# A change to a kernel

A Trainium2 kernel in raw Bass. Each change is traced through the code before it is run; then its result is given, and at the end why.

## The inputs

From the reference program:

~~~python
kernel_name = 'mk_seq_preln_d2_jaxref_r8_526a00'
~~~

The reference program's inputs, by name, type and shape:

~~~text
L0_attn_x: float32 [8, 256, 256]
L0_attn_weight_qkv: float32 [3072, 256]
L0_attn_weight_proj: float32 [256, 2048]
L0_ffn_weight: float32 [256, 256]
L0_ffn_bias: float32 [256]
L0_ffn_ln_gamma: float32 [256]
L0_ffn_ln_beta: float32 [256]
L1_attn_W_in: float32 [768, 256]
L1_attn_b_in: float32 [768]
L1_attn_W_out: float32 [256, 256]
L1_attn_b_out: float32 [256]
L1_ffn_wq_gate: int32 [704, 256]
L1_ffn_s_gate: float32 [704]
L1_ffn_wq_up: int32 [704, 256]
L1_ffn_s_up: float32 [704]
L1_ffn_wq_down: int32 [256, 704]
L1_ffn_s_down: float32 [256]
~~~

## The kernel

This version passes the check below. Parts that the changes do not touch are left out, as marked.

~~~python
from contextlib import ExitStack
import numpy as np
import concourse.bass as bass
from concourse import mybir
F32 = mybir.dt.float32
F32R = mybir.dt.float32r
I32 = mybir.dt.int32
ALU = mybir.AluOpType
ACT = mybir.ActivationFunctionType
AX = mybir.AxisListType
P = 128
NB = 8
S = 256
D = 256
# ... lines 15 to 19 left out
J = NH // 2
HEADS_PER_GROUP = NH // NG
H = 64
# ... lines 23 to 25 left out
HID = 704
ZERO_POINT = 128.0
HT = -(-HID // P)
HLAST = HID - (HT - 1) * P
# ... lines 30 to 32 left out
def build(nc, x_in, wk_in, wv_in, wq_in, wp_in, wt_in, gb_in, bias_in, bin_in, win_in, wout_in, wgu_in, sgu_in,
          wd_in, rope_in, out):
    with ExitStack() as ctx:
        def sb(name, shape, dt=F32):
            return ctx.enter_context(nc.sbuf_tensor(name, shape, dt))
        def sem(name):
            return ctx.enter_context(nc.semaphore(name))
# ... lines 40 to 47 left out
        raw = sb("raw", [P, NRAW, CH])
# ... lines 49 to 75 left out
        hT = [room.rearrange("p (a s) -> p a s", a=2) for room in
# ... lines 77 to 86 left out
        raw_gu, raw_d = rawf[:, 2560:2560 + 4 * HID], rawf[:, 2560 + 4 * HID:2560 + 4 * HID + HT * D]
# ... lines 88 to 106 left out
        gate = flat_prob[:, 0:512]
        k_square = gate.rearrange("p (t d) -> p t d", t=ST)
        hidden = [rawf[:, 512 * (i + 1):512 * (i + 2)] for i in range(2)]
# ... lines 110 to 112 left out
        l_moments = sb("linear_moments", [P, ST, 2])
# ... lines 114 to 125 left out
        s_gu = sb("s_gu", [P, 2, HT])
        s_shifted = sb("s_gu_shifted", [P, 2, HT])
# ... lines 128 to 135 left out
        t_moments = sb("ternary_moments", [P, ST, 2])
# ... lines 137 to 141 left out
        bank = [ctx.enter_context(nc.psum_tensor(f"bank{i}", [P, 512], F32)) for i in range(8)]
        bM, bQ, bS0, bS1, bT0, bT1, bO, bY = bank
# ... lines 144 to 152 left out
        s_mo = sem("ln_moments")
# ... lines 154 to 162 left out
        s_vp = sem("v_in_psum")
# ... lines 164 to 180 left out
        s_ohi = sem("o_hi")
        s_olo = sem("o_lo")
# ... lines 183 to 187 left out
        s_zero = sem("zero_point_subtracted")
        s_lwhi = sem("late_layers_weights_hi")
        s_gwlo = sem("gated_weights_split")
        s_dwlo = sem("down_weights_split")
        s_los = sem("lo_parts_summed")
# ... lines 193 to 205 left out
        s_fb = sem("ternary_bias_added")
# ... lines 207 to 210 left out
        s_fp = sem("ternary_out_in_psum")
        s_fa = sem("ternary_added")
# ... lines 213 to 251 left out
        s_gn = sem("gated_xn_ready")
# ... lines 253 to 255 left out
        s_gg = sem("gate_in_psum")
        s_gu_ = sem("up_in_psum")
        s_gs = sem("gate_ready")
        s_gh = sem("hidden_ready")
        s_ghh = sem("hidden_hi")
        s_ghl = sem("hidden_lo")
        s_gd = sem("down_in_psum")
# ... lines 263 to 268 stand in the diff
        out_v = out.rearrange("b (t p) d -> b p t d", p=P)
        EARLY = ["k", ("q", 0)]
        LATE = ["v", ("q", 1), ("p", 0), ("q", 2), ("p", 1), ("q", 3), ("p", 2), ("p", 3)]
# ... lines 272 to 281 left out
        def piece(src, room, first, last, rows=P):
# ... lines 283 to 286 left out
        down_room = [down[:, a].rearrange("p i n -> p (i n)") for a in range(2)]
        LAYER_WEIGHTS = [
# ... lines 289 to 294 left out
        IN0, IN1, GU0, OUT, GU1, DOWN0, DOWN1 = range(7)
# ... lines 296 to 303 left out
        def wait_apart(eng, semaphore, value):
            eng.wait_ge(semaphore, value)
            if not isinstance(value, int):
                eng.sem_inc(s_carrier, 1)
# ... lines 308 to 313 left out
        def f32(ap):
            return ap.bitcast(F32)
        block = ctx.enter_context(nc.Block())
        @block.sync
        def _(sp):
# ... lines 319 to 329 left out
            for dst, src in ((biases, bias_in), (b_in, bin_in), (gamma_beta, gb_in), (s_gu, sgu_in), (rope, rope_in)):
                sp.dma_start(dst[:], src).then_inc(s_tab, 16)
# ... lines 332 to 335 left out
            for e in range(2):
                rows = wout_in[:, 0:D].rearrange("(i e) n -> e i n", e=2)[e]
# ... lines 338 to 352 left out
        def _(pool):
# ... lines 354 to 376 left out
            def ternary_bias(n):
                wait_apart(pool, s_fn, n + 1)
                add_row(n, 0).then_inc(s_fb, 1)
# ... lines 380 to 395 left out
            def linear_scale(n):
# ... lines 397 to 417 left out
            def normalise(n, j):
                wait_apart(pool, s_ri, J * n + j + 1)
                for r, (a, b) in enumerate(((0, P), (P, 3 * P))):
                    m = pool.tensor_scalar(prob[:, j % 2, 0, a:b], prob[:, j % 2, 0, a:b], rowinv[:, j % 2, r:r + 1], None, ALU.mult)
                m.then_inc(s_pn0, 1)
            def late_lo(i):
# ... lines 424 to 427 left out
                pool.tensor_tensor(lo, raw[:, n % NRAW, :], f32(hi), ALU.subtract).then_inc(s_wpool, 1)
            def gated_weights_lo(n, part):
                src, (high, low), _ = LAYER_WEIGHTS[n]
                at = slice(part * HID // 2, (part + 1) * HID // 2)
                pool.wait_ge(s_lwhi, n + 1)
                pool.tensor_tensor(low[:, at], src[:, at], f32(high[:, at]), ALU.subtract).then_inc(s_gwlo, 1)
            def in_weights_lo(n):
                src, (high, low), _ = LAYER_WEIGHTS[n]
                pool.wait_ge(s_lwhi, n + 1)
# ... lines 437 to 465 left out
            normalise(0, 0)
            normalise(0, 1)
# ... lines 468 to 471 left out
                batch(n, False)
            batch(NB - 1, True)
# ... lines 474 to 486 stand in the diff
                k_inverse(n)
                q_rotate(n)
                if n == 0:
# ... lines 490 to 495 stand in the diff
                xs = x[:, bass.ds(ST * b, ST), :]
                wait_apart(pool, s_gsc, b + 1)
                pool.tensor_tensor(xs, xs, scaled[q][:, :, :], ALU.add).then_inc(s_ga, 1)
            pool.sem_inc(s_ga, 2)
            def gated(m, first, last):
# ... lines 501 to 506 stand in the diff
                    inv_std(NB + 2 * m + 3)
            gated(0, True, False)
# ... lines 509 to 511 left out
        def mm3(pe, out, lhs, rhs, first, last, passes=PASSES):
            for i, (a, b) in enumerate(passes):
                m = pe.matmul(out, lhs(a), rhs(b), start=first and i == 0, stop=last and i == len(passes) - 1,
# ... lines 515 to 517 left out
        def _(pe):
# ... lines 519 to 523 left out
            def x_transpose(n):
                pe.wait_ge(s_xn, n + 1)
                if not (isinstance(n, int) and n == 0):
                    pe.wait_ge(*((s_ctc, 1) if isinstance(n, int) and n == 1 else (s_fa, n - 1)))
# ... lines 528 to 539 left out
            def v_project(n, t):
# ... lines 541 to 547 left out
                m.then_inc(s_vp, 1)
# ... lines 549 to 558 left out
            def scores(n, j):
# ... lines 560 to 562 left out
                first = isinstance(n, int) and n == 0 and j == 0
# ... lines 564 to 585 left out
            def attend(n, j):
# ... lines 587 to 616 left out
            def batch(n, last):
                for j in range(J):
                    p_transpose(n, j)
                    first = isinstance(n, int) and n == 0 and j == 0
# ... lines 621 to 643 left out
                    if isinstance(n, int) and n == 0 and j == 3:
                        linear_constants()
                    if j == 5 and last:
# ... lines 647 to 655 stand in the diff
                if not last:
                    v_project(n + 1, 0)
                else:
                    linear_kv(1, 0)
# ... lines 660 to 663 left out
            def ternary(n, out):
# ... lines 665 to 672 left out
                m.then_inc(s_fp, 1)
# ... lines 674 to 681 left out
            def linear_transpose(n):
                pe.wait_ge(s_ln, n + 1)
                if n == 0:
                    pe.wait_ge(s_fa, NB - 1)
# ... lines 686 to 689 left out
            def linear_kv(n, t):
# ... lines 691 to 704 left out
            def linear_q(n):
# ... lines 706 to 745 left out
            def linear(n):
# ... lines 747 to 757 left out
                if n == NB - 2:
                    pe.wait_ge(s_los, 4)
                    pe.wait_ge(s_lAc, n)
                    pe.matmul(bO[:, 8:12], ones[:, :], lo_sums[:, :], start=True, stop=True).then_inc(s_lop, 1)
# ... lines 762 to 765 left out
            bG, bU, bD = (bS0, bT0), (bS1, bT1), (bQ, bO)
            def gated_transpose(b):
                pe.wait_ge(s_gn, b + 1)
# ... lines 769 to 773 left out
            def gate_and_up(m, i, weight_parts):
# ... lines 775 to 781 left out
                if i == HT - 1:
                    wait_apart(pe, s_gh, u - 1)
                    for k in range(KT):
                        mm = mm3(pe, bG[i % 2][:, :], lambda a: gate_up_last[a][:, k].rearrange("p g n -> p (g n)"),
                                 lambda a: xT4[:, m, a, k, :], k == 0, k == KT - 1, PASSES[:1 + weight_parts])
                    mm.then_inc(s_gg, 1)
                    return
                for g, (bank_of, done) in enumerate(((bG, s_gg), (bU, s_gu_))):
                    if not (isinstance(m, int) and m == 0 and i < 2):
                        wait_apart(pe, s_gh, u - 1)
                    for k in range(KT):
# ... lines 793 to 808 stand in the diff
                        at = b * S + t * P
                        if i == HT - 1:
                            mm = mm3(pe, bD[b][:, t * D:(t + 1) * D], lambda a: hT[i % 3][:, 0, at:at + P],
                                     lambda a: down[:, a, i, :], False, True, ((0, 0), (0, 1))[:weight_parts])
                        else:
                            mm = mm3(pe, bD[b][:, t * D:(t + 1) * D], lambda a: hT[i % 3][:, a, at:at + P],
# ... lines 815 to 853 left out
            def rest(weight_parts):
                gate_and_up(0, 0, weight_parts)
                linear_sum(NB - 1)
                gate_and_up(0, 1, weight_parts)
                linear_out(NB - 1)
                gated(0, True, False, weight_parts)
# ... lines 860 to 867 stand in the diff
                rest(2)
            with pe.Else():
                rest(1)
        @block.scalar
        def _(act):
            def hi(out, src, waits, done):
                act.wait_ge(*waits)
                act.activation(out, src, ACT.Copy).then_inc(done, 1)
            def early(i):
                n = CHUNKS.index(EARLY[i])
                act.wait_ge(s_raw[n], 16)
                act.activation(chunk_parts(EARLY[i])[1][0], raw[:, n % NRAW, :], ACT.Copy).then_inc(s_whi, 1)
            def late_hi(i):
                n = CHUNKS.index(LATE[i])
                act.wait_ge(s_raw[n], 16)
                act.activation(chunk_parts(LATE[i])[1][0], raw[:, n % NRAW, :], ACT.Copy).then_inc(s_wph, 1)
# ... lines 884 to 895 left out
            def o_hi(n, j):
                hi(oT[:, j % 2, 0], bO[:, :], (s_op, J * n + j + 1), s_ohi)
            def exps(n, j):
                t = J * n + j
                act.wait_ge(s_nm, t + 1)
                for i in range(2):
                    for r, (a, b) in enumerate(((0, P), (P, 3 * P))):
                        m = act.activation(prob[:, j % 2, i, a:b], prob[:, j % 2, i, a:b], ACT.Exp, scale=SCALE,
                                           bias=negmax[:, 2 * i + r:2 * i + r + 1],
                                           accum_out=rowsum[:, 2 * i + r:2 * i + r + 1])
                m.then_inc(s_ex, 1)
# ... lines 907 to 912 stand in the diff
                        act.wait_ge(s_rawt, 16)
                        act.activation(abs_w, raw_t, ACT.Abs, accum_out=abs_sum[:, 0:1]).then_inc(s_abs, 1)
                    if j == 0:
# ... lines 916 to 920 left out
                    if j == 2 and not (isinstance(n, int) and n == 0):
                        ternary_hi(n - 1)
                    if j == 4:
                        linear_x_hi(0, 0) if last else x_hi(n + 1)
                    if isinstance(n, int) and n == 0:
                        if j == 2:
                            constants_by_feature()
# ... lines 928 to 963 stand in the diff
                src, (high, _), _ = LAYER_WEIGHTS[n]
                if n in (GU0, GU1):
                    act.wait_ge(s_zero, INTS.index(n) + 1)
                else:
                    act.wait_ge(s_rawl[LANDED[n][0]], LANDED[n][1])
                if n in (DOWN0, DOWN1):
                    act.activation(high, src.bitcast(I32), ACT.Copy, bias=-ZERO_POINT).then_inc(s_lwhi, 1)
                elif n in (IN0, IN1):
                    for some, hi in zip(by_pairs(src), by_halves(high)):
                        m = act.activation(hi, some, ACT.Copy)
                    m.then_inc(s_lwhi, 1)
                else:
                    act.activation(high, src, ACT.Copy).then_inc(s_lwhi, 1)
            def sum_lo(n):
# ... lines 978 to 987 stand in the diff
                for k in range(KT):
                    m = act.activation(z[:, k * S:(k + 1) * S], ternary_bank(n)[:, k * S:(k + 1) * S], ACT.Identity,
                                       bias=gamma_beta[:, 1, k:k + 1], scale=gamma_beta[:, 0, k:k + 1])
                m.then_inc(s_fz, 1)
                act.wait_ge(s_fz, n + 1)
                act.activation(zT[:, 0].rearrange("p k s -> p (k s)"), z, ACT.Copy).then_inc(s_fhi, 1)
            def linear_x_hi(n, q):
                hi(xTs[q][:, 0].rearrange("p k s -> p (k s)"), bM[:, :], (s_lT, n + 1), s_lhi)
            def gated_x_hi(b, m=0, q=None):
                q = b if q is None else q
                act.wait_ge(s_gT, b + 1)
                act.activation(xT4[:, m, 0, :, q * S:(q + 1) * S], bM[:, :].rearrange("p (k s) -> p k s", k=KT),
                               ACT.Copy).then_inc(s_ghi, 1)
            def linear_residual(n):
                act.wait_ge(s_ln, n + 1)
                for t in range(ST):
                    xs = x[:, bass.ds(ST * n + t, 1), :].rearrange("p o d -> p (o d)")
                    m = act.activation(xs, xs, ACT.Identity, bias=l_scale[:, 1, ST * n + t:ST * n + t + 1],
                                       scale=l_scale[:, 0, ST * n + t:ST * n + t + 1])
                m.then_inc(s_lres1, 1)
# ... lines 1008 to 1022 left out
            def constants():
                act.wait_ge(s_ctp, 1)
                act.activation(rope[:, :, :, 1, :], bM[:, :].rearrange("p (f t s) -> p f t s", f=2, t=ST), ACT.Copy).then_inc(s_ctc, 1)
            bKV = ((bS0, bS1), (bT0, bT1))
            def linear_k(n, t):
                out = bKV[n % 2][t]
                act.wait_ge(s_kvp, ST * n + t + 1)
                act.activation(k_sb[n % 2][:, t, :], out[:, 0:D], ACT.Copy).then_inc(s_lke, 1)
                if n > 0 and t == 0:
                    act.wait_ge(s_lkb, n)
                m = act.activation(k_square[:, t, :], out[:, 0:D], ACT.Square, accum_out=k_norm[:, t:t + 1])
                if t == ST - 1:
                    m.then_inc(s_lsq, 1)
            def linear_q(n):
                act.wait_ge(s_qTp, n + 1)
                if n == 0:
                    act.wait_ge(s_qbias, 1)
                if n > 1:
                    act.wait_ge(s_lylo, n - 1)
                act.activation(q_sb[n % 2][:, 1, :], bQ[:, S:2 * S], ACT.Identity, bias=q_bias[:, 1:2]).then_inc(s_lqe, 1)
            def linear_y(n):
# ... lines 1044 to 1046 left out
                act.activation(A_sb[:, :], bO[:, 0:2], ACT.Copy).then_inc(s_lAc, 1)
# ... lines 1048 to 1051 left out
                for e in range(2):
                    act.activation(yT[:, 0, e, :], q_sb[n % 2][:, e, :], ACT.Copy, scale=A_sb[:, e:e + 1]).then_inc(s_lyhi, 1)
            def linear(n):
# ... lines 1055 to 1060 left out
                linear_q(n)
                if n == NB - 1:
                    gated_x_hi(1)
                if n < NB - 2:
                    linear_residual(n + 2)
                if n == 1:
                    for i in (DOWN0, DOWN1):
# ... lines 1068 to 1094 stand in the diff
            x_hi(0)
            early(1)
            late_hi(0)
# ... lines 1098 to 1103 left out
            exps(0, 0)
# ... lines 1105 to 1107 left out
            exps(0, 1)
            batch(0, False)
            act.wait_ge(s_tab, 16 * 6)
# ... lines 1111 to 1122 stand in the diff
            gated(NB // 2 - 1, False, True)
        @block.vector
        def _(dve):
            def x_tile(b, t):
                return x[:, bass.ds(ST * b + t, 1), :].rearrange("p o d -> p (o d)")
            def ln_moments(call, b):
                for t in range(ST):
                    m = dve.bn_stats(stats[:, t, :], x_tile(b, t))
                m.then_inc(s_st, 1)
                wait_apart(dve, s_st, call + 1)
                for t in range(ST):
                    m = dve.bn_aggr(moments[:, t, :], stats[:, t, :])
                m.then_inc(s_mo, 1)
# ... lines 1136 to 1142 left out
            def lo(out, src, hi, waits, done):
                dve.wait_ge(*waits)
                dve.tensor_tensor(out, src, f32(hi), ALU.subtract).then_inc(done, 1)
            def early(i):
                n = CHUNKS.index(EARLY[i])
                hi, low = chunk_parts(EARLY[i])[1]
# ... lines 1149 to 1165 left out
            def pT_lo(n, j, part):
                pT, src = ((pT0, bT0[:, :]), (pT1, bT1[:, 0:2 * P]))[part]
                lo(pT[:, 1], src, pT[:, 0], (s_pThi, 2 * (J * n + j) + part + 1), s_pTlo)
            def o_lo(n, j):
                lo(oT[:, j % 2, 1], bO[:, :], oT[:, j % 2, 0], (s_ohi, J * n + j + 1), s_olo)
            def row_max(n, j):
# ... lines 1172 to 1175 left out
                dve.tensor_tensor(prob[:, j % 2, :, 0:P], halves[:, :, 0], diagonal, ALU.add).then_inc(s_sc, 1)
# ... lines 1177 to 1189 left out
                dve.tensor_scalar(negmax[:, :], rowmax[:, :], -SCALE, None, ALU.mult).then_inc(s_nm, 1)
            def normalise(n, j):
                t = J * n + j
                dve.wait_ge(s_ex, t + 1)
                dve.reciprocal(rowinv[:, j % 2, :], rowsum[:, :]).then_inc(s_ri, 1)
                dve.wait_ge(s_ri, t + 1)
                for r, (a, b) in enumerate(((0, P), (P, 3 * P))):
                    m = dve.tensor_scalar(prob[:, j % 2, 1, a:b], prob[:, j % 2, 1, a:b],
                                          rowinv[:, j % 2, 2 + r:3 + r], None, ALU.mult)
                m.then_inc(s_pn1, 1)
            def add_y(n):
                dve.wait_ge(s_yp, n + 1)
                xs = x[:, bass.ds(ST * n, ST), :].rearrange("p t d -> p (t d)")
                dve.tensor_tensor(xs, bY[:, :], xs, ALU.add).then_inc(s_ya, 1)
            def batch(n, last):
                for j in range(J):
# ... lines 1206 to 1222 left out
                    if j == 4:
                        linear_x_lo(0, 0) if last else x_lo(n + 1)
                    if j == 0 and not (isinstance(n, int) and n == 0):
                        ternary_moments(n - 1)
                    if j == 2 and not last:
                        if isinstance(n, int):
                            dve.wait_ge(s_x[n + 1], 16)
# ... lines 1230 to 1238 stand in the diff
                    if last:
# ... lines 1240 to 1259 stand in the diff
            def ternary_weights(part):
                if part == 0:
                    dve.wait_ge(s_absp, 1)
                    dve.tensor_scalar(scale_eps[:, :], bM[:, 0:1], 1.0 / (D * D), EPS, ALU.mult, ALU.add).then_inc(s_half, 1)
                    dve.wait_ge(s_half, 1)
                    dve.tensor_scalar(half_scale[:, 0:1], scale_eps[:, :], 0.5, None, ALU.mult)
                    dve.tensor_scalar(half_scale[:, 1:2], scale_eps[:, :], -0.5, None, ALU.mult).then_inc(s_half, 1)
# ... lines 1267 to 1269 left out
                if part == 2:
                    dve.wait_ge(s_tpos, 1)
                    dve.scalar_tensor_tensor(ternary_neg[:, :], raw_t, half_scale[:, 1:2], ternary_pos[:, :], ALU.is_lt,
                                             ALU.subtract).then_inc(s_tpos, 1)
                if part == 3:
                    dve.wait_ge(s_tpos, 2)
                    dve.tensor_scalar(tern.rearrange("p k n -> p (k n)"), ternary_neg[:, :], -1.0, None, ALU.mult).then_inc(s_tern, 1)
            def out_weights_lo():
                src, (high, low), _ = LAYER_WEIGHTS[OUT]
                lo(low, src, high, (s_lwhi, OUT + 1), s_outlo)
            def kv_bias_lo():
                dve.wait_ge(s_bhi, 1)
                for some, hi in zip(by_pairs(b_in[H:P, D:3 * D]), by_halves(kv_bias[H:P])):
                    m = dve.tensor_tensor(hi, some, f32(hi), ALU.subtract)
                m.then_inc(s_blo, 1)
            def linear_moments(n):
                wait_apart(dve, s_fa, n + 1)
                for t in range(ST):
                    m = dve.bn_stats(l_stats[:, t, :], x_tile(n, t))
                m.then_inc(s_lst, 1)
                wait_apart(dve, s_lst, n + 1)
                wait_apart(dve, s_lrs, n + 1)
                for t in range(ST):
                    m = dve.bn_aggr(l_moments[:, t, :], l_stats[:, t, :])
                m.then_inc(s_lmo, 1)
# ... lines 1295 to 1300 left out
            def ternary_moments(n):
                wait_apart(dve, s_ya, n + 1)
                for t in range(ST):
                    m = dve.bn_stats(t_stats[:, t, :], x_tile(n, t))
                m.then_inc(s_fst, 1)
                wait_apart(dve, s_fst, n + 1)
                for t in range(ST):
                    m = dve.bn_aggr(t_moments[:, t, :], t_stats[:, t, :])
                m.then_inc(s_fmo, 1)
                dve.wait_ge(s_fmo, n + 1)
                dve.tensor_scalar(t_variance[:, :], t_moments[:, :, 1], 1.0 + EPS, EPS * EPS, ALU.mult, ALU.add).then_inc(s_fvar, 1)
            def ternary_apply(n):
                dve.wait_ge(s_frs, n + 1)
                for t in range(ST):
                    m = dve.tensor_scalar(txn[:, t, :], x_tile(n, t), t_moments[:, t, 0:1], t_rstd[:, t:t + 1],
                                          ALU.subtract, ALU.mult)
                m.then_inc(s_fn, 1)
            def ternary_lo(n):
                lo(zT[:, 1].rearrange("p k s -> p (k s)"), z_of(n), zT[:, 0].rearrange("p k s -> p (k s)"), (s_fhi, n + 1), s_flo)
            def add_bank(n, out_bank, out_ready, residual_ready, done):
                dve.wait_ge(out_ready, n + 1)
                dve.wait_ge(residual_ready, n + 1)
                xs = x[:, bass.ds(ST * n, ST), :].rearrange("p t d -> p (t d)")
                dve.tensor_tensor(xs, out_bank[:, :], xs, ALU.add).then_inc(done, 1)
            def linear_apply(n):
                dve.wait_ge(s_lrs, n + 2)
                dve.wait_ge(*((s_xTp, NB) if n == 0 else (s_lT, n)))
                for t in range(ST):
                    u = ST * n + t
                    m = dve.tensor_scalar(xn[:, t, :], x_tile(n, t), l_neg_mean[:, u:u + 1], l_rstd[:, u:u + 1],
                                          ALU.add, ALU.mult)
                m.then_inc(s_ln, 1)
            def linear_x_lo(n, q):
                lo(xTs[q][:, 1].rearrange("p k s -> p (k s)"), bM[:, :], xTs[q][:, 0].rearrange("p k s -> p (k s)"), (s_lhi, n + 1), s_llo)
            bKV = ((bS0, bS1), (bT0, bT1))
            def k_cosine(n):
# ... lines 1337 to 1340 left out
                dve.tensor_tensor(k_cos[q], k, cos, ALU.mult).then_inc(s_lkc, 1)
            def q_products(n):
                dve.wait_ge(s_lqe, n + 1)
                if n == 0:
                    dve.wait_ge(s_ctc, 1)
                else:
                    dve.wait_ge(s_lqr, n)
                q = bQ[:, 0:S].rearrange("p (t s) -> p t s", t=ST)
                dve.scalar_tensor_tensor(q_cos, q, q_bias[:, 0:1], cos_T, ALU.add, ALU.mult)
                for e in range(2):
                    into, of = slice(e * H, (e + 1) * H), slice((1 - e) * H, (2 - e) * H)
                    m = dve.scalar_tensor_tensor(q_sin[into], q[of], q_bias[of, 0:1], sin_T[of], ALU.add, ALU.mult)
                m.then_inc(s_lqc, 1)
            def linear_kv(n):
                dve.wait_ge(s_lr, n + 1)
                dve.wait_ge(s_lki, n + 1)
                if n > 0:
                    dve.wait_ge(s_lA, n)
                for t in range(ST):
                    m = dve.scalar_tensor_tensor(kv[:, t, :], k_sb[n % 2][:, t, :], k_inv[:, t:t + 1],
                                                 bKV[n % 2][t][:, D:2 * D], ALU.mult, ALU.mult)
                m.then_inc(s_lkv, 1)
            def linear_y_lo(n):
                for e in range(2):
                    dve.wait_ge(s_lyhi, 2 * n + e + 1)
                    m = dve.scalar_tensor_tensor(yT[:, 1, e, :], q_sb[n % 2][:, e, :], A_sb[:, e:e + 1],
# ... lines 1367 to 1403 stand in the diff
                else:
                    dve.wait_ge(s_gT, b)
                ln_apply(NB + b, b).then_inc(s_gn, 1)
            def gated_x_lo(b, m=0, q=None):
                q = b if q is None else q
                dve.wait_ge(s_ghi, b + 1)
                dve.tensor_tensor(xT4[:, m, 1, :, q * S:(q + 1) * S], bM[:, :].rearrange("p (k s) -> p k s", k=KT),
                                  f32(xT4[:, m, 0, :, q * S:(q + 1) * S]), ALU.subtract).then_inc(s_glo, 1)
            def hidden_tile(m, i):
                u = HT * m + i
                if i < HT - 1:
                    dve.wait_ge(s_gu_, (HT - 1) * m + i + 1)
                dve.wait_ge(s_gs, u + 1)
                if not (isinstance(m, int) and m == 0 and i < 2):
                    dve.wait_ge(s_ghl, u - 1)
                if i < HT - 1:
                    up, scale, rows = bU[i % 2], s_gu[:, 1, i:i + 1], slice(0, P)
                else:
                    up, scale, rows = bG[i % 2], s_shifted[:, 1, i:i + 1], slice(HLAST, 2 * HLAST)
                dve.scalar_tensor_tensor(hidden[i % 2][rows, :], up[rows, :], scale[rows], gate[rows, :], ALU.mult,
                                         ALU.mult).then_inc(s_gh, 1)
            def hidden_lo(m, i):
                dve.wait_ge(s_ghh, HT * m + i + 1)
                room = hT[i % 3]
                if i < HT - 1:
                    dve.tensor_tensor(room[:, 1], hidden[i % 2][:, :], f32(room[:, 0]), ALU.subtract).then_inc(s_ghl, 1)
                else:
                    rows = slice(HLAST, 2 * HLAST)
                    dve.tensor_tensor(room[0:HLAST, 0], hidden[i % 2][rows, :], f32(room[rows, 0]), ALU.subtract).then_inc(s_ghl, 1)
            def scale_down(b, q):
                dve.wait_ge(s_gd, b + 1)
                dve.wait_ge(s_ga, b + 1)
# ... lines 1436 to 1443 stand in the diff
                        scale_down(2 * m - 2, 0)
                    if i == 3 and not last:
                        gated_x_lo(2 * m + 2, m + 1, 0)
                    if i > 0:
                        if not (first and i == 1):
                            hidden_lo(m, i - 1)
                    elif not first:
# ... lines 1451 to 1453 left out
                    if not last:
# ... lines 1455 to 1458 left out
                        if i == 2:
                            dve.wait_ge(s_gn, 2 * m + 3)
                        if i in (0, 2) and not (first and i == 0):
                            ln_moments(NB + 2 * m + 2 + i // 2, 2 * m + 2 + i // 2)
            bG, bU, bD = (bS0, bT0), (bS1, bT1), (bQ, bO)
# ... lines 1464 to 1479 left out
            normalise(0, 1)
            batch(0, False)
            dve.wait_ge(s_tab, 16 * 6)
            for b in range(2, NB):
                dve.wait_ge(s_x[b], 16)
# ... lines 1485 to 1496 stand in the diff
            ln_moments(NB + 2, 2)
            hidden_tile(0, 0)
            linear_y_lo(NB - 1)
            hidden_tile(0, 1)
            gated_apply(2)
            hidden_lo(0, 0)
            add_bank(NB - 1, bY, s_lo, s_lres, s_la)
            gated(0, True, False)
# ... lines 1505 to 1511 stand in the diff
                dve.wait_ge(s_gsc, b + 1)
                xs = x[:, ST * b:ST * (b + 1), :]
                dve.tensor_tensor(xs, xs, scaled[q][:, :, :], ALU.add).then_inc(s_gl, 1)
def kernel(**inputs):
# ... lines 1516 to 1519 left out
    def rows(*vectors):
# ... lines 1521 to 1524 left out
    last = {k: w[k].T for k in ("L1_ffn_wq_gate", "L1_ffn_wq_up", "L1_ffn_wq_down")}
# ... lines 1526 to 1561 left out
~~~

## The check

Each version is built for the chip and then run in the instruction-level simulator with its race detector on. The run must end, and the outputs must be finite and agree with the reference within bounds. A version can fail by a data race, a semaphore race, a deadlock, NaN or inf, wrong values, a read of memory that it has not written, or a refusal by the build. The simulator fills memory that was never written with NaN and refuses most reads of bytes that still belong to an earlier tile.

## Change 1, to the kernel above

~~~diff
--- before.py
+++ after.py
@@ -263,6 +263,10 @@
         s_gsc = sem("down_scaled")
         s_ga = sem("gated_added")
         s_gl = sem("gated_last_pair_added")
+        s_zs = sem("last_gate_half_ready")
+        s_zh = sem("last_hidden_half_ready")
+        s_zhh = sem("last_hidden_half_hi")
+        s_zhl = sem("last_hidden_half_lo")
         s_carrier = sem("wait_carrier")
         s_out = sem("out_stored")
         x_v = x_in.rearrange("b (t p) d -> b p t d", p=P)
@@ -474,13 +478,6 @@
             def linear(n):
                 if n == 1:
                     inv_std_twice(NB - 1)
-                if n in (1, 2):
-                    gated_weights_lo(GU1, 2 * n - 2)
-                    gated_weights_lo(GU1, 2 * n - 1)
-                if n == 2:
-                    ternary_bias(NB - 1)
-                if n == 4:
-                    linear_scale(NB - 1)
                 if n >= NB - 2:
                     inv_std(n + 2)
                 k_rotate(n)
@@ -490,6 +487,12 @@
                     linear_bias(1)
                 if n < NB - 2:
                     linear_bias(n + 2)
+                if n == 2:
+                    ternary_bias(NB - 1)
+                if n == 3:
+                    linear_scale(NB - 1)
+                if 0 < n < 5:
+                    gated_weights_lo(GU1, n - 1)
             for n in range(NB):
                 linear(n)
             def finish(b, q):
@@ -501,6 +504,8 @@
                 if not last:
                     inv_std(NB + 2 * m + 2)
                 if not first:
+                    if not last:
+                        wait_apart(pool, s_gn, 2 * m + 3)
                     for q in range(2):
                         finish(2 * m - 2 + q, q)
                 if not last:
@@ -647,9 +652,9 @@
                         linear_q(0)
                     if j >= 6 and last:
                         linear_kv(0, j - 6)
-                    attend(n, j)
                     if j == 6 and last:
                         linear_transpose(1)
+                    attend(n, j)
                     if j > 0:
                         weights(n, late={1: 3, 3: 5, 5: 7, 7: 8}.get(j, 0))
                         out_project(n, j - 1)
@@ -793,16 +798,21 @@
                         mm = mm3(pe, bank_of[i % 2][:, :], lambda a: gate_up[a][:, g, k, i * P:(i + 1) * P],
                                  lambda a: xT4[:, m, a, k, :], k == 0, k == KT - 1, PASSES[:1 + weight_parts])
                     mm.then_inc(done, 1)
-            def down_project(m, i, weight_parts):
+            def down_project(m, i, weight_parts, half=None):
                 u = HT * m + i
-                pe.wait_ge(s_ghl, u + 1)
+                if half is None:
+                    pe.wait_ge(s_ghl, u + 1)
+                elif i == HT - 1:
+                    pe.wait_ge(s_zhl, half + 1)
+                elif half == 0:
+                    pe.wait_ge(s_ghl, u + 1)
                 if i == 0:
                     if isinstance(m, int) and m == 0:
-                        pe.wait_ge(s_dwlo, 1)
+                        pe.wait_ge(s_dwlo, 2)
                         pe.wait_ge(s_lqe, NB)
                         pe.wait_ge(s_lqc, NB)
                         pe.wait_ge(s_lAc, NB)
-                for b in range(2):
+                for b in range(2) if half is None else (half,):
                     if i == 0 and not (isinstance(m, int) and m == 0):
                         pe.wait_ge(s_gsc, 2 * m - 1 + b)
                     for t in range(ST):
@@ -860,8 +870,9 @@
                 with pe.Fori(1, NB // 2 - 1) as m:
                     gated(m, False, False, weight_parts)
                 gated(NB // 2 - 1, False, True, weight_parts)
-                for i in (HT - 2, HT - 1):
-                    down_project(NB // 2 - 1, i, weight_parts)
+                for half in range(2):
+                    for i in (HT - 2, HT - 1):
+                        down_project(NB // 2 - 1, i, weight_parts, half)
             pe.wait_ge(s_flag, 1)
             flag = pe.value_load(lo_flag[0:1, 0:1])
             with pe.If(flag != 0):
@@ -907,6 +918,14 @@
             def batch(n, last):
                 for j in range(J):
                     pT_hi(n, j)
+                    if last:
+                        if j == 0:
+                            subtract_zero_point(GU0, 0)
+                            subtract_zero_point(GU0, 1)
+                        if j == 2:
+                            late_layer_hi(IN1)
+                        if j in (3, 4):
+                            subtract_zero_point(GU1, j - 3)
                     if isinstance(n, int) and n == 0 and j + 4 < len(LATE):
                         late_hi(j + 4)
                     if j == 0 and isinstance(n, int) and n == 0:
@@ -928,36 +947,31 @@
                         if j == 3:
                             constants()
                     if last:
-                        if j == 0:
-                            subtract_zero_point(GU0)
-                        if j in (1, 2):
-                            if j == 1:
-                                act.wait_ge(s_vp, 2 * NB)
-                            late_layer_hi(IN0 if j == 1 else IN1)
+                        if j == 1:
+                            act.wait_ge(s_vp, 2 * NB)
+                            late_layer_hi(IN0)
                         if j == 3:
                             act.wait_ge(s_qp, J * NB - 2)
                             late_layer_hi(GU0)
-                        if j == 4:
-                            subtract_zero_point(GU1)
                         if j == 5:
                             kv_bias_hi()
-                        if j in (6, 7):
-                            linear_k(0, j - 6)
-                    if j == J - 1 and last:
-                        linear_x_hi(1, 1)
+                            linear_q(0)
+                            o_hi(n, j)
+                        if j == 6:
+                            exps(n, J - 1)
+                            linear_k(0, 0)
+                            o_hi(n, j)
+                            linear_x_hi(1, 1)
+                            linear_residual(0)
+                            late_layer_hi(OUT)
+                        if j == J - 1:
+                            linear_k(0, 1)
                     if j == J - 1:
                         o_hi(n, j)
-                    if j < J - 2 or not last:
+                    if j < J - 3 or not last:
                         exps(*ahead(n, j, 2))
-                    if j < J - 1:
+                    if j < J - 3 or j < J - 1 and not last:
                         o_hi(n, j)
-                    if last:
-                        if j == 5:
-                            linear_q(0)
-                            linear_residual(0)
-                        if j == 6:
-                            late_layer_hi(OUT)
-                            late_layer_hi(GU1)
                 if not last:
                     v_hi(n + 1, 0)
             def late_layer_hi(n):
@@ -978,10 +992,12 @@
                 src, (_, low), rows = LAYER_WEIGHTS[n]
                 i = INTS.index(n)
                 act.activation(src, f32(low), ACT.Abs, accum_out=lo_sums[0:rows, i:i + 1]).then_inc(s_los, 1)
-            def subtract_zero_point(n):
-                src = LAYER_WEIGHTS[n][0]
+            def subtract_zero_point(n, half):
+                src = LAYER_WEIGHTS[n][0][:, half * HID:(half + 1) * HID]
                 act.wait_ge(s_rawl[LANDED[n][0]], LANDED[n][1])
-                act.activation(src, src.bitcast(I32), ACT.Copy, bias=-ZERO_POINT).then_inc(s_zero, 1)
+                m = act.activation(src, src.bitcast(I32), ACT.Copy, bias=-ZERO_POINT)
+                if half:
+                    m.then_inc(s_zero, 1)
             def ternary_hi(n):
                 act.wait_ge(s_fT, n + 1)
                 z = z_of(n)
@@ -1068,27 +1084,46 @@
                         late_layer_hi(i)
                     act.wait_ge(s_gwlo, 4)
                     sum_lo(GU0)
-                if n == 3:
+                if n == 5:
+                    act.wait_ge(s_dwlo, 2)
+                    sum_lo(DOWN0)
+                    sum_lo(DOWN1)
                     act.wait_ge(s_gwlo, 8)
                     sum_lo(GU1)
-                if n == 4:
-                    act.wait_ge(s_dwlo, 1)
-                    sum_lo(DOWN0)
-                    sum_lo(DOWN1)
             bG = (bS0, bT0)
-            def gated_tile(m, i):
+            def tile_rows(i):
+                return (slice(0, P),) * 2 if i < HT - 1 else (slice(0, HLAST), slice(HLAST, 2 * HLAST))
+            def gated_silu(m, i):
                 u = HT * m + i
                 act.wait_ge(s_gg, u + 1)
                 if not (isinstance(m, int) and m == 0 and i == 0):
                     act.wait_ge(s_gh, u)
-                src_rows, rows = (slice(0, P),) * 2 if i < HT - 1 else (slice(0, HLAST), slice(HLAST, 2 * HLAST))
+                src_rows, rows = tile_rows(i)
                 act.activation(gate[rows, :], bG[i % 2][src_rows, :], ACT.Silu, scale=s_gu[src_rows, 0, i:i + 1]).then_inc(s_gs, 1)
-                act.wait_ge(s_gh, u + 1)
+            def hidden_hi(m, i):
+                rows = tile_rows(i)[1]
+                act.wait_ge(s_gh, HT * m + i + 1)
                 act.activation(hT[i % 3][rows, 0], hidden[i % 2][rows, :], ACT.Copy).then_inc(s_ghh, 1)
+            def last_tile():
+                u = HT * (NB // 2) - 1
+                act.wait_ge(s_gg, u + 1)
+                act.wait_ge(s_gh, u)
+                low = slice(HLAST, 2 * HLAST)
+                for b in range(2):
+                    of = slice(b * S, (b + 1) * S)
+                    act.activation(gate[low, of], bG[(HT - 1) % 2][0:HLAST, of], ACT.Silu,
+                                   scale=s_gu[0:HLAST, 0, HT - 1:HT]).then_inc(s_zs, 1)
+                for b in range(2):
+                    of = slice(b * S, (b + 1) * S)
+                    act.wait_ge(s_zh, b + 1)
+                    act.activation(hT[(HT - 1) % 3][low, 0, of], hidden[(HT - 1) % 2][low, of], ACT.Copy).then_inc(s_zhh, 1)
             def gated(m, first, last):
                 for i in range(HT):
-                    if not (first and i == 0):
-                        gated_tile(m, i)
+                    if last and i == HT - 1:
+                        last_tile()
+                    elif not (first and i == 0):
+                        gated_silu(m, i)
+                        hidden_hi(m, i)
                     if i in (2, 4) and not last:
                         gated_x_hi(2 * m + 1 + i // 2, m + 1, i // 2 - 1)
             early(0)
@@ -1111,12 +1146,14 @@
             with act.Fori(1, NB - 1) as n:
                 batch(n, False)
             batch(NB - 1, True)
+            late_layer_hi(GU1)
             linear_residual(1)
             linear_residual(2)
             for n in range(1, NB):
                 linear(n)
-            gated_tile(0, 0)
+            gated_silu(0, 0)
             linear_y(NB - 1)
+            hidden_hi(0, 0)
             gated(0, True, False)
             with act.Fori(1, NB // 2 - 1) as m:
                 gated(m, False, False)
@@ -1230,9 +1267,10 @@
                         ln_moments(n + 1, n + 1)
                     if j == 3 and not last:
                         x_apply(n + 1)
-                    if isinstance(n, int) and n == 0 and j >= 3:
+                    if isinstance(n, int) and n == 0 and j > 3:
                         ternary_weights(j - 3)
                     if j == 2 and isinstance(n, int) and n == 0:
+                        ternary_weights(0)
                         pick_q_bias()
                     if j == J - 1 and not (isinstance(n, int) and n == 0) and not last:
                         linear_moments(n - 1)
@@ -1240,20 +1278,20 @@
                         if j == 3:
                             linear_apply(0)
                         if j == 5:
+                            kv_bias_lo()
                             linear_apply(1)
+                            o_lo(n, j)
                         if j == 6:
+                            normalise(n, J - 1)
                             q_products(0)
-                            linear_moments(NB - 2)
-                        if j == 7:
+                            o_lo(n, j)
                             linear_x_lo(1, 1)
                     if j == J - 1:
                         o_lo(n, j)
-                    if j < J - 2 or not last:
+                    if j < J - 3 or not last:
                         normalise(*ahead(n, j, 2))
-                    if j < J - 1:
+                    if j < J - 3 or j < J - 1 and not last:
                         o_lo(n, j)
-                    if j == 5 and last:
-                        kv_bias_lo()
                 if not last:
                     v_lo(n + 1, 0)
                     add_y(n)
@@ -1367,37 +1405,40 @@
                                                  f32(yT[:, 0, e, :]), ALU.mult, ALU.subtract)
                 m.then_inc(s_lylo, 1)
             def linear(n):
-                if n > 1:
-                    linear_x_lo(n + 1, (n + 1) % 2) if n + 1 < NB else gated_x_lo(0)
-                if n >= NB - 2:
-                    ln_moments(n + 2, n + 2 - NB)
+                linear_x_lo(n + 1, (n + 1) % 2) if n + 1 < NB else gated_x_lo(0)
                 linear_y_lo(n - 1)
+                if n == 1:
+                    ternary_moments(NB - 1)
                 k_cosine(n)
-                linear_apply(n + 2) if n < NB - 2 else gated_apply(n + 2 - NB)
-                q_products(n)
-                linear_kv(n)
-                if n == 1:
-                    linear_x_lo(2, 0)
-                    ternary_apply(NB - 1)
-                if n == 2:
-                    ternary_lo(NB - 1)
-                if n == 3:
-                    for i in (DOWN0, DOWN1):
-                        src, (high, low), _ = LAYER_WEIGHTS[i]
-                        dve.wait_ge(s_lwhi, i + 1)
-                        m = dve.scalar_tensor_tensor(low, src.bitcast(I32), -ZERO_POINT, f32(high), ALU.add, ALU.subtract)
-                    m.then_inc(s_dwlo, 1)
-                if n == NB - 1:
-                    gated_x_lo(1)
                 if n == NB - 2:
                     dve.wait_ge(s_lop, 1)
                     dve.tensor_reduce(lo_sum[:, :], bO[:, 8:12], AX.X, ALU.add).then_inc(s_lor, 1)
                     dve.wait_ge(s_lor, 1)
                     dve.tensor_scalar(lo_flag[:, :], lo_sum[:, :], 0.0, None, ALU.is_gt).then_inc(s_flag, 1)
+                linear_apply(n + 2) if n < NB - 2 else gated_apply(n + 2 - NB)
+                q_products(n)
+                if n == NB - 1:
+                    gated_x_lo(1)
+                linear_kv(n)
+                if n == 1:
+                    ternary_apply(NB - 1)
+                if n == 2:
+                    ternary_lo(NB - 1)
+                if n == 3:
+                    add_bank(NB - 1, bO, s_fp, s_fb, s_fa)
                 add_bank(n - 1, bY, s_lo, s_lres, s_la)
                 if n == 3:
-                    add_bank(NB - 1, bO, s_fp, s_fb, s_fa)
                     linear_moments(NB - 1)
+                if n == 4:
+                    down_weights_lo(0, 3 * D, DOWN0)
+                if n == 5:
+                    down_weights_lo(3 * D, HT * D, DOWN1)
+                if n in (NB - 3, NB - 2):
+                    ln_moments(n + 3, n + 3 - NB)
+            def down_weights_lo(first, last, landed):
+                dve.wait_ge(s_lwhi, landed + 1)
+                dve.scalar_tensor_tensor(down_room[1][:, first:last], raw_d[:, first:last].bitcast(I32), -ZERO_POINT,
+                                         f32(down_room[0][:, first:last]), ALU.add, ALU.subtract).then_inc(s_dwlo, 1)
             def gated_apply(b):
                 if isinstance(b, int) and b == 0:
                     dve.wait_ge(s_lT, NB)
@@ -1436,8 +1477,26 @@
                 for t in range(ST):
                     m = dve.tensor_tensor(scaled[q][:, t, :], bD[q][:, t * D:(t + 1) * D], biases[:, 2, :], ALU.mult)
                 m.then_inc(s_gsc, 1)
+            def last_tile():
+                u = HT * (NB // 2) - 1
+                low, room = slice(HLAST, 2 * HLAST), hT[(HT - 1) % 3]
+                dve.wait_ge(s_ghl, u - 1)
+                for b in range(2):
+                    of = slice(b * S, (b + 1) * S)
+                    dve.wait_ge(s_zs, b + 1)
+                    dve.scalar_tensor_tensor(hidden[(HT - 1) % 2][low, of], bG[(HT - 1) % 2][low, of],
+                                             s_shifted[low, 1, HT - 1:HT], gate[low, of], ALU.mult, ALU.mult).then_inc(s_zh, 1)
+                for b in range(2):
+                    of = slice(b * S, (b + 1) * S)
+                    dve.wait_ge(s_zhh, b + 1)
+                    dve.tensor_tensor(room[0:HLAST, 0, of], hidden[(HT - 1) % 2][low, of], f32(room[low, 0, of]),
+                                      ALU.subtract).then_inc(s_zhl, 1)
             def gated(m, first, last):
                 for i in range(HT):
+                    if last and i == HT - 1:
+                        hidden_lo(m, i - 1)
+                        last_tile()
+                        break
                     if not (first and i < 2):
                         hidden_tile(m, i)
                     if i == 1 and not first:
@@ -1485,12 +1544,12 @@
             with dve.Fori(1, NB - 1) as n:
                 batch(n, False)
             batch(NB - 1, True)
+            linear_moments(NB - 2)
+            out_weights_lo()
             k_cosine(0)
             linear_apply(2)
             linear_kv(0)
             add_y(NB - 1)
-            ternary_moments(NB - 1)
-            out_weights_lo()
             for n in range(1, NB):
                 linear(n)
             dve.wait_ge(s_gn, 2)
@@ -1505,7 +1564,6 @@
             with dve.Fori(1, NB // 2 - 1) as m:
                 gated(m, False, False)
             gated(NB // 2 - 1, False, True)
-            hidden_lo(NB // 2 - 1, HT - 1)
             for q in range(2):
                 b = NB - 2 + q
                 scale_down(b, q)
~~~

### Trace

1. Hunks in order.
 - Four new semaphores: s_zs, s_zh, s_zhh, s_zhl.
 - Pool `linear`: `gated_weights_lo(GU1, ...)` parts 0..3 go from n=1,2 to n=1..4. `ternary_bias` moves after the rotations of n=2, and `linear_scale` moves from n=4 to n=3.
 - Pool `gated`: adds a wait `s_gn >= 2m+3` before `finish`.
 - PE: `linear_transpose(1)` now precedes `attend(n, 6)`. `down_project` gains `half`, and s_dwlo becomes 2. The tail goes half by half.
 - ACT: `subtract_zero_point` is split. The last batch, the hi loads, `sum_lo` and the gated tiles are reordered.
 - DVE: the last batch and `linear` are reordered, down lo is split, and `last_tile` is added.

2. Semaphore s_zero. `late_layer_hi` waits `s_zero, INTS.index(n) + 1`. Only half 1 increments, so GU0 gives 1 and GU1 gives 2. Does that increment cover half 0? Both activations are on ScalarE, which is strict FIFO, and the reader is also ACT; the total is unchanged. Slice `half * HID:(half + 1) * HID` covers 0..1408. GU width is 2*HID if `raw_gu` (4*HID) holds two layers, and 4*HID = 2816 over GU0 and GU1 gives 1408 each. `gated_weights_lo` part p takes `part * HID // 2`, four parts making 1408, which agrees.

3. Order of s_lwhi. The counter is shared: a wait for layer n is `s_lwhi, n + 1`, with IN0, IN1, GU0, OUT, GU1, DOWN0, DOWN1 as 0..6. New ACT order: IN0 at j=1, IN1 at the head of j=2, GU0 at j=3, OUT at j=6, GU1 after `batch(NB - 1, True)`, DOWN0 and DOWN1 in `linear(1)`. The order is kept. GU1's second zero-point half at j=4 precedes its hi.

4. The last ACT batch, counted for o_hi and exps. Old: exps(ahead by 2) for j=0..5, o_hi each j. New: j=0..4 take exps(j+2), giving 2..6, then o_hi. At j=5, o_hi is inside the block; exps(7) moves to j=6 before `linear_k(0, 0)`. At j=5 `j < J - 3` is 5<5, false, so neither repeats. At j=6, o_hi once; at j=7, o_hi by the J-1 line. All eight occur. DVE: normalise 2..6 for j=0..4, `o_lo` at 5, normalise 7 and o_lo at 6, o_lo at 7. They match.

5. Does exps(7) at j=6 deadlock? It needs s_nm 8J, from DVE row_max(7), whose call is in the omitted lines 1206-1222. ACT at j=6 first runs pT_hi(6), needing PE p_transpose(6), which needs prob 6 normalised; that was done at j=4. If DVE's row_max(7) sits at an early j, nothing in it needs ACT's j=6. PE: p_transpose(7) needs s_pn0/s_pn1 for tile 7, reached after j=6 work. PE j=6 runs p_transpose(6), `linear_kv(0, 0)`, `linear_transpose(1)`, `attend(6)`, `out_project(5)`. out_project(5) needs o_hi(5) and o_lo(5), both done at j=5 now.

6. bO between attends. Is o_hi(6) reachable before `linear_x_hi(1, 1)`? attend(6) follows `linear_transpose(1)` on PE. `linear_transpose(1)` waits `s_ln >= 2`, from DVE `linear_apply(1)` at j=5. `linear_apply(1)` waits `s_lrs >= 3` and `s_lT >= 1`. The s_lT 1 comes from `linear_transpose(0)`, on an omitted PE line before. s_lrs 3 comes from Pool, for the third linear statistics, from in-loop `linear_moments(n - 1)` calls; n=1..6 gives 0..5. No change there. Its bank is bM (`linear_x_hi` reads bM), so it must follow reads by `linear_x_lo(0,0)`; that is at j=4 for DVE. Program order holds and DVE `linear_apply(1)` comes after it with `s_ln`.

7. ACT `linear_k(0, 0)` at j=6 waits `s_kvp >= 1`, produced by `linear_kv(0, 0)` on PE at j=6, before attend(6). It uses bS0; PE's linear_kv(0,0) overwriting bS0 must wait for the scores in it being read. Scores for tile 7: exps read `prob`, with row_max reading PSUM on DVE. That wait is in the omitted lines. kv needs the v bias: does `linear_kv(0,0)` wait for s_blo? DVE `kv_bias_lo` waits `s_bhi`, set by ACT `kv_bias_hi()` at j=5, now ahead of `linear_apply(1)`. ACT j=5: pT_hi(5), kv_bias_hi, linear_q(0), o_hi(5). DVE's lo of pT(5) comes before kv_bias_lo and needs only pT_hi. No cycle.

8. ACT `linear_q(0)` at j=5 precedes o_hi(5): it waits `s_qTp >= 1`, from PE `linear_q(0)`, whose line shows immediately above `if j >= 6 and last`, before `attend(n, j)`. PE's linear_q(0) needs xTs[0] hi/lo, set at j=4. It also reaches bQ; ACT takes the upper half `bQ[:, S:2 * S]`, and DVE `q_products(0)` the lower half. DVE q_products now follows normalise(7), which waits s_ex 8J, and ACT exps(7) is ahead on ACT without needing DVE's q_products. `s_lqe >= 1` also orders it after ACT's bQ read.

9. Does ACT `linear_x_hi(1, 1)` at j=6 have its source? s_lT 2 comes from PE `linear_transpose(1)` before attend(6). `linear_residual(0)` waits `s_ln >= 1` and overwrites x tiles 0, after linear_apply(0) read them. It uses l_scale from Pool, which an earlier s_lrs-type signal precedes. DVE reads x of batch 0 only there. `late_layer_hi(OUT)` stays at j=6.

10. Removed DVE item: `linear_moments(NB - 2)` moves from j=6 to after the batch; it waits `s_fa >= 7`, for batch 6's ternary add. Its follow-ups on Pool are in omitted lines. `linear_transpose(0)` waits `s_fa, NB - 1`, unchanged. Does Pool's `inv_std_twice` for NB-2 sit before something DVE needs first? Pool `batch(NB-1, True)` is omitted in part; DVE executes linear_moments(6) without waiting on later Pool work except `s_lrs >= 7`, from the previous statistic. Closed as far as printed.

11. `ternary_moments(NB - 1)` now falls in `linear(1)`, after `linear_x_lo(2, 0)` and `linear_y_lo(0)`. Pool `linear(1)` starts with `inv_std_twice(NB - 1)`, presumably waiting the ternary variance, before k_rotate(1). DVE before it: linear_x_lo(2) needs s_lhi 3, from PE linear_transpose(2), from linear_apply(2), which is already done. linear_y_lo(0) needs ACT yT from A, from linear_kv(0), done, and from q rotation by Pool in `linear(0)`. No dependence on Pool's linear(1). Then k_cosine(1) follows. No cycle.

12. `linear_x_lo(n+1)` for n=1 is now at the top: calls 2, 3..7, then gated_x_lo(0) at n=7. Each once. `linear_apply(n+2)` waits `s_lT >= n+2`. In `linear(1)`, linear_apply(3) overwrites xn after s_lT 3. Fine.

13. `add_bank(NB - 1, bO, s_fp, s_fb, s_fa)` in linear(3) now precedes `add_bank(2, bY, ...)`. s_fb 8 comes from Pool `ternary_bias(7)` in linear(2) after its rotations, needing s_fn 8 from DVE linear(1). s_fp 8 needs PE ternary, fed by `ternary_lo` at n=2. Then linear_moments(7) waits s_fa 8, `s_lrs >= 8` from the earlier statistic; Pool `linear_scale(7)` at n=3 end waits DVE's moments at the end of linear(3). Pool before it needs k_cosine(3) and q_products(3), already issued. DVE linear(4) needs Pool only afterwards. `linear_apply(6)` at n=4 waits s_lrs 8: available from linear_moments(7)? `n + 2` = 6 at n=4, the DVE call passes n+2=6, so the wait is `s_lrs >= 8`. That is Pool's result for moments 7, computed at Pool linear(3) end after `linear_bias(5)` and q_rotate(3). Previously Pool did it at the start of linear(4), the same requirement. Pool's linear_bias(5) needs earlier applies. Closed.

14. s_dwlo becomes two increments: DOWN0 at n=4, DOWN1 at n=5. `down_room[1][:, first:last]` with [0:768] and [768:1536]; raw_d is HT*D = 6*256 = 1536 wide. Layer rows: HLAST = 704-640 = 64. Tile 5 of down holds 64 real rows, yet DOWN1's new operand takes all 128 partitions over 768..1536. Does DOWN1 end before HT*D? The pre-change code used LAYER_WEIGHTS src shapes, and `rows=P` in `piece(src, room, first, last, rows=P)` suggests one piece with fewer rows.

15. Is that a read of unwritten bytes? The old split per landing could be DOWN0 = [0, 5*D) with 128 rows, DOWN1 = the last tile with HLAST rows, rather than halves. Then columns 1280:1536, partitions 64..127 of `down_room[0]` would be unwritten unless something fills them, and columns 768:1280 would be ready earlier. Order is safe either way: DOWN1's wait is s_lwhi 7, which covers DOWN0. But the last tile contracts 128 rows: `lambda a: hT[i % 3][:, 0, at:at + P]` with `down[:, a, i, :]`, where rows 64.. of hT hold hi and rows 0..63 hold lo. So down's tile 5 must carry the weights in both halves of the partitions, all 128 written on both `a`. Reads of 128 rows on `down[:, 1, 5]` were already made under weight_parts 2, so full-height raw and high data are implied, whether by duplication or another piece.

16. Under a split at 5*D, would the first call read columns written by DOWN0's hi only? [0:768] lies inside [0:1280]; the second call covers the rest after both. `sum_lo(DOWN0)` and `sum_lo(DOWN1)` run at ACT n=5 after `s_dwlo >= 2`, then `s_gwlo >= 8`. sum_lo writes Abs into src, raw data, and DVE finished reading src by s_dwlo 2. Good.

17. s_los to flag deadlock. PE `linear(6)` waits `s_los, 4`, from ACT linear(5)'s tail; DVE linear(6) waits s_lop before `linear_apply`/`gated_apply(0)` and `q_products(6)`. PE issues that matmul late in linear(6), after `s_lAc >= 6`; which PE work precedes it is in lines 747-757 left out. ACT's linear_y for 5 runs in its linear(6) and needs A from PE linear_sum(5), fed by DVE linear_kv(5). `k_cosine(6)` is before the flag wait. If PE `linear(6)` waited on gated_apply(0) or q_products(6) beforehand it would hang, but the printed lines do not show that. bO[:, 8:12] is read by DVE before PE reuses bO for later A.

18. `ln_moments(n + 3, n + 3 - NB)` for n=5,6 gives calls 8,9 on batches 0,1, at the tail after `add_bank(4)` and `add_bank(5)`. Batches 0 and 1 are final after add_bank(1) at n=2. gated_apply(0) at n=6 needs Pool `inv_std(8)`, at Pool linear(6) start; moments 8 precede. Good. `stats` reuse is ordered by inv's readers as the call order is kept.

19. Last tile. i=5, `bG[1]` = bT0, hidden[1], hT[2]. ACT writes gate halves after s_gh u=23: DVE hidden_tile counts give 23 before it. DVE `last_tile` waits s_zs, then s_ghl u-1 = 22; hidden_lo(4) just raised 23. hidden[1] was last read by tile 3. hT[2] earlier held tile 2, read by down_project(2) on PE; ACT's write of hT[2] needs that done. The old hidden_hi had no PE wait either; PE's gate of tile 5 (s_gg 24) follows down_project(2) or (3) in queue order, and MATMULs complete in order. ACT reads bT0 rows 0:64 at half 1 while DVE reads rows 64:128: different quadrants. DVE writes room[0:64], reading room[64:128] after s_zhh. Operands hidden and room both start at partition 64, so quadrants agree.

20. PE tail: half 0 does tile 4 (s_ghl 23) then tile 5 (s_zhl 1); half 1 skips the tile 4 wait, already met. The increment of s_gd lies in omitted lines; bD halves are bQ and bO, so DVE reading bQ during bO writes is in a different bank. scale_down(6) then needs s_gd 7, consistent only if s_gd increments per b, as `s_gd, b + 1` implies. s_ghh and s_ghl readers of value 24 are gone with the old trailing hidden_lo. ACT's s_gh 24 wait is gone too.

21. Pool's new wait `s_gn, 2m+3` before finish: for m=1, 5, DVE's gated_apply(4), needing inv_std(12), issued earlier in the same call. DVE needs s_ga for scale_down(2m-2+q), `s_ga >= b+1`, and Pool starts with `sem_inc(s_ga, 2)`, so scale_down(2) needs s_ga 3, met by finish(0) in m=1. scale_down(2m-2) at i=1 for m=1 is batch 0, needing s_ga 1, met; batch 1 needs 2, met. gated_apply(4) precedes i=2 by its `s_gn` wait. No cycle. This register-valued wait uses `wait_apart`, with its carrier.

22. `ternary_weights(0)` moves to j=2 of batch 0 on DVE, waiting s_absp: the PE sum of abs_sum. ACT makes abs at j=0. It reads bM[:, 0:1], whose next PE writer is the constants or x_transpose, gated by s_ctc; the s_half or other wait is unprinted. PE's abs matmul is likewise unprinted, so its position at j≤2 stays unshown.

23. Weighing: every counter traced balances, and the moved reads keep their producers. Riskiest is the half-by-half last tile on hT[2] and bT0, closed by `s_zs`, `s_zhh`, `s_zhl`; the DVE flag wait moved ahead of `gated_apply(0)` is next. No fault follows from the printed lines, so a pass is the forecast, with moderate doubt from unseen waits.

Verdict before the run: it passes the check (chance of passing: 68 in 100).

### Result

The version passed the check. It also gave the right result on a Trainium2 chip.

## Why change 1 passed

A near version failed with a data race:

~~~text
RaceCondition: Single-core race (core 0)
READ(raw) without proper synchronization with prior op WRITE(raw) which is Activation instruction #680, but this READ is only synchronized with Activation instructions through #677.
Prior Instruction I-4459 : ACT Activation wait:S[down_weights_split]>=1 out=[dt.float32@raw_set+5376:[[7168, 128], [1, 1280]], dt.float32@lo_sums_set+2:[[4, 128], [1, 1]]] in=[dt.float32@big_set+10240:[[12288, 128], [1, 1280]], 0, 1, 0] func=ActivationFunctionType.Abs  update:S[lo_parts_summed]++1
[cut]
~~~

From that version to this one (the hunks that bear on the fault; 9 others are left out):

~~~diff
--- before.py
+++ after.py
@@ -1074,7 +1086,6 @@
                     sum_lo(GU0)
                 if n == 5:
-                    act.wait_ge(s_dwlo, 1)
+                    act.wait_ge(s_dwlo, 2)
                     sum_lo(DOWN0)
-                    act.wait_ge(s_dwlo, 2)
                     sum_lo(DOWN1)
                     act.wait_ge(s_gwlo, 8)
~~~

The tight place is the raw down-weight buffer. DVE reads it in two pieces, `down_weights_lo(0, 3 * D, DOWN0)` and `down_weights_lo(3 * D, HT * D, DOWN1)`: columns 0–767 and 768–1535. ACT's `sum_lo` then overwrites it, landing by landing, with the Abs of the lo part, and the landings split elsewhere. The near version's message shows an Abs writing 1280 columns at `raw_set+5376`. 2560 + 4·704 = 5376 is the start of `raw_d`, and 1280 is 5·D, so DOWN0 covers columns 0–1279.

In the near version that write waited only for `S[down_weights_split]>=1`, the first DVE piece, while columns 768–1279 were still to be read by the second. The message cuts off the reader's name; likely it is that second DVE `scalar_tensor_tensor`.

This version puts `act.wait_ge(s_dwlo, 2)` before `sum_lo(DOWN0)`, so both reads finish before either write. The kernel before the change was protected by one increment, issued after both DVE reads, ahead of `wait_ge(s_dwlo, 1)`. The deciding rule comes from code and message: an engine's overwrite must be synchronized with every other engine's read of its range. The Trainium skill's picture supports it: engines run in parallel and only semaphores order them. The chip run was also right.

The trace in hindsight. Step 16 decided it: 768 lies inside 1280, yet ACT writes only after `s_dwlo >= 2`. The message settles step 15's open split as 5·D.

These steps hold a false statement. Step 13, "That is Pool's result for moments 7": `linear_moments(7)` itself waits `s_lrs` 8 before its `bn_aggr`, so 8 exists before those moments; `linear_apply(6)` waits for the result of moments 6. Step 6, "for the third linear statistics": `linear_moments(2)` likewise waits for 3, so 3 belongs to batch 1, the second. Step 9, "DVE reads x of batch 0 only there": `ternary_moments(0)` and `linear_moments(0)` read it earlier, and `add_bank(0, ...)` in `linear(1)` reads it later, after its wait on `s_lres`. Step 19 has the waits of DVE `last_tile` in the wrong order: `dve.wait_ge(s_ghl, u - 1)` stands before the loop that waits `s_zs`. Neither changes the forecast.

Steps 5, 7, 10, 15, 17, 19, 20, 21 and 22 leaned on left-out lines; the pass settles their deadlock and ordering doubts for the simulator, and the correct chip run stands separately. Step 23 ranked the last tile riskiest; the near version broke at the place step 16 closed.

To carry over. When a change splits one guarded read into pieces with separate increments, compare each piece's column range with the range of every later overwrite, and make the overwrite wait for all pieces that overlap it.
